# A change to a kernel

A Trainium2 kernel in raw Bass. Each change is traced through the code before it is run; then its result is given, and at the end why.

## The inputs

From the reference program:

~~~python
kernel_name = 'mk_recurrent_d2_jaxref_r8_4bae57'
~~~

The reference program's inputs, by name, type and shape:

~~~text
L0_attn_x: float32 [16, 512, 128]
L0_attn_Wq: float32 [128, 1024]
L0_attn_Wkv: float32 [128, 64]
L0_attn_null_kv: float32 [64]
L0_attn_Wout: float32 [1024, 128]
L0_ffn_w_gate: int32 [384, 128]
L0_ffn_w_up: int32 [384, 128]
L0_ffn_w_down: int32 [128, 384]
L1_attn_W_qkv: float32 [128, 384]
L1_attn_b_qkv: float32 [384]
L1_attn_W_proj: float32 [128, 128]
L1_attn_b_proj: float32 [128]
L1_ffn_Win: float32 [128, 64]
L1_ffn_bin_: float32 [64]
L1_ffn_W1: float32 [64, 16]
L1_ffn_b1: float32 [64, 16]
L1_ffn_W2: float32 [64, 16]
L1_ffn_b2: float32 [64]
L1_ffn_Wout: float32 [64, 128]
L1_ffn_bout: float32 [128]
~~~

## The kernel

This version passes the check below. Parts that the changes do not touch are left out, as marked.

~~~python
from contextlib import ExitStack
import numpy as np
import concourse.bass as bass
from concourse import mybir
F32 = mybir.dt.float32
F32R = mybir.dt.float32r
BF16 = mybir.dt.bfloat16
I32 = mybir.dt.int32
ALU = mybir.AluOpType
ACT = mybir.ActivationFunctionType
P = 128
B, T, D = 16, 512, 128
NB = T // P
H = 16
NG = 4
GH = H // NG
D0 = 64
D1 = D // H
HID = 384
NHID = HID // P
M1, IN1 = 64, 16
NE = M1 * IN1 // P
EPS = 1e-5
CHAIN = (10, 15)
RING = 6
NEG = -1e30
DEQ = 1.0 / 127.0
RES = {}
# ... lines 29 to 34 left out
NRES = _at
STG = {"wq": (0, 2048), "qk": (2048, 3072), "sel": (3072, 4096), "exp": (4096, 5120)}
NSTG = 5120
ST2 = {"nullsel": (0, 1024), "null": (1024, 1088)}
NST2 = 1088
KOFF = (0, 512, 1024, 896)
def kw(kb):
    return T - P * kb
def units(layer, *heads):
    return [((kind, layer, h, u), 0.6) for u in range(3) for kind, h in heads]
def first_half():
    s = [(("ln", 0), 2), (("xt", 0), 3), (("kv",), 2), (("vs",), 2), (("prep0", 0), 2), (("prep0", 1), 2), (("prep0", 2), 2)]
    s += units(0, ("sm", 0)) + [(("prep0", 3), 2), (("gate", 0), 1), (("up", 0), 1)]
    s += units(0, ("sm", 1)) + [(("gate", 1), 1), (("up", 1), 1)]
    s += units(0, ("sm", 2)) + [(("gate", 2), 1), (("up", 2), 1)] + units(0, ("sm", 3))
    s += [(("max", 0, 0), 1), (("down",), 3), (("mt", 0, 0), 1), (("prep0", 4), 1)]
    for g in range(NG):
        h, more = GH * g, g + 1 < NG
        s += units(0, ("st", h), ("sm", h + 4)) if more else units(0, ("st", h))
        if more:
            s += [(("prep0", h + 5), 1)]
        s += units(0, ("st", h + 1), ("sm", h + 5)) if more else units(0, ("st", h + 1))
        if more:
            s += [(("prep0", h + 6), 1)]
        s += [(("av0", h // 2), 2.5)]
        s += units(0, ("st", h + 2), ("sm", h + 6)) if more else units(0, ("st", h + 2))
        if more:
            s += [(("prep0", h + 7), 1)]
        s += units(0, ("st", h + 3), ("sm", h + 7)) if more else units(0, ("st", h + 3))
        if more:
            s += [(("max", 0, g + 1), 0.5)]
        s += [(("av0", h // 2 + 1), 2.5)]
        if more:
            s += [(("mt", 0, g + 1), 0.5)]
            if g + 2 < NG:
                s += [(("prep0", h + 8), 1)]
        s += [(("den", g), 2.5)]
    return s + [(("denc",), 1)]
def second_half():
    s = [(("lt",), 3), (("rt",), 2)] + [(("norm", p), 1) for p in range(H // 2)] + [(("out0",), 9), (("ln", 1), 4), (("xt", 1), 3)]
    s += [(("prep1", 0), 3), (("v1",), 2), (("s1",), 2), (("ex", 0), 1), (("ex", 1), 1)] + units(1, ("sm", 0))
    s += [(("ex", 2), 1), (("ex", 3), 1)] + units(1, ("sm", 1)) + [(("con", 0), 1), (("ex", 4), 1), (("ex", 5), 1)]
    s += units(1, ("sm", 2)) + [(("ex", 6), 1), (("ex", 7), 1)] + units(1, ("sm", 3))
    s += [(("max", 1, 0), 1), (("con", 1), 1), (("mt", 1, 0), 1), (("prep1", 1), 2), (("ffo",), 2)]
    for g in range(NG):
        h, more = GH * g, g + 1 < NG
        for j in range(GH):
            s += units(1, ("st", h + j), ("sm", h + GH + j)) if more else units(1, ("st", h + j))
        if more:
            s += [(("max", 1, g + 1), 1)]
        s += [(("av1", g), 3)]
        if more:
            s += [(("mt", 1, g + 1), 1)]
        if g + 2 < NG:
            s += [(("prep1", g + 2), 2)]
    return s + [(("tr", n), 1) for n in range(NB)] + [(("att",), 2), (("proj",), 2)]
def merged(first, second, until=0.97):
    at, t = [], 0
    total = sum(w for _, w in first)
    for stp, w in first:
        at.append((t, 0, len(at), stp))
        t += w
    t, k = 0, until * total / sum(w for _, w in second)
    for stp, w in second:
        at.append((t * k, 1, len(at), stp))
        t += w
    order = [stp for *_, stp in sorted(at)]
    for one, other in ((("lt",), ("gate", 0)), (("out0",), ("down",)), (("down",), ("ex", 0)), (("vs",), ("xt", 1)),
                       (("xt", 0), ("ln", 1)), (("lt",), ("max", 0, 0)), (("proj",), ("denc",))):
        assert order.index(one) < order.index(other), (one, other)
    return order
def bank_plan(steps):
    uses, order = [0] * 8, {}
    turns = {"st": 0, "sm": 0, "any": 0}
    def take(name, pool):
        if pool == "st":
            bank = turns[pool] % 3
        elif pool == "sm":
            bank = 3 + turns[pool] % 2
        elif pool == "any":
            bank = 5 + turns[pool] % 2
        else:
            bank = 7
        if pool in turns:
            turns[pool] += 1
        order[name] = (bank, uses[bank])
        uses[bank] += 1
    for st in steps:
        kind = st[0]
        if kind in ("st", "sm"):
            take(st, kind)
        elif kind == "prep1":
            take(("prep1", "q", st[1]), "any")
            take(("prep1", "k", st[1]), "any")
        elif kind == "den":
            if st[1] == 0:
                take(("den",), "sums")
        elif kind not in ("ln", "max", "denc"):
            take(st, "any")
    return order, uses
class Trip:
    def __init__(self, steps, full, banks, bank_filled, bank_drained):
        self.steps = steps
        self.unit, self.uses = bank_plan(steps)
        self.full, self.banks, self.bank_filled, self.bank_drained = full, banks, bank_filled, bank_drained
        self.missing = [0] * 8
    def _before(self, i, b):
        return 0 if isinstance(i, int) and i == 0 else i * self.full[b] - self.missing[b]
    def _plan(self, name):
        return self.unit[name[0] if isinstance(name[0], tuple) else name]
    def has(self, *name):
        return name in self.unit
    def bank(self, *name):
        return self.banks[self._plan(name)[0]]
    def filled(self, *name):
        return self.bank_filled[self._plan(name)[0]]
    def drained(self, *name):
        return self.bank_drained[self._plan(name)[0]]
    def nth(self, i, *name):
        b, k = self._plan(name)
        return self._before(i, b) + (k + 1)
    def after(self, i, *name):
        b, k = self._plan(name)
        return self._before(i, b) + (k + 2)
    def distinct(self, own, *names):
        last = {}
        for name in names:
            b, k = self.unit[name]
            if b != (self.unit[own][0] if own else None) and k >= self.unit[last.get(b, name)][1]:
                last[b] = name
        return last.values()
    def earlier(self, i, b):
        return self._before(i, b) + 1
def two_layers(nc, x_d, res_d, stg_d, st2_d, wout_d, wg_d, wu_d, wd_d, out_d):
    with ExitStack() as ctx:
        def sb(name, shape, dt=F32):
            return ctx.enter_context(nc.sbuf_tensor(name, shape, dt))
        def sem(name):
            return ctx.enter_context(nc.semaphore(name))
# ... lines 174 to 179 left out
        wout = sb("wout", [P, H // 2, P])
        wdown = sb("wdown", [P, NHID, P])
        null_out = sb("null_out", [P, P])
# ... lines 183 to 190 left out
        v0, s_null = sb("v0", [P, NB, D0]), sb("s_null", [P, H, NB])
        cut, cut1 = sb("cut", [P, 2, T], F32R), sb("cut1", [P, T], F32R)
        q_two, q_max = sb("q_two", [P, RING, T], F32R), sb("q_max", [P, RING, T], F32R)
        q1_st, k1_st = sb("q1_st", [P, 2, T], F32R), sb("k1_st", [P, T], F32R)
        k1_head = sb("k1_head", [P, 2 * GH, T], F32R)
        o0, o1 = sb("o0", [P, H // 2, T]), sb("o1", [P, NG, T])
        probs = sb("probs0", [P, GH, 1280]), sb("probs1", [P, GH, 1280])
        v1 = sb("v1", [P, NB, H * (D1 + 1) + 32 - (D1 + 1)])
# ... lines 199 to 205 left out
        rt_r, rt_f = cut1, k1_st[:].bitcast(F32)
        gated0, f1 = sb("gated0", [P, T]), sb("f1", [P, T])
        hg, hidden, pieces = f1, o1[:, 0:NHID], o1
        th = att_t = den_s
        s_parts, att = cut1[:], xn[:].rearrange("p n (h d) -> p n h d", h=H)
        g1 = xf
        rec1 = sb("rec1", [P, 2, H])
        masked = sb("masked", [P, 2, T], BF16)
        banks = [ctx.enter_context(nc.psum_tensor(f"bank{n}", [P, T], F32)) for n in range(8)]
        stage = probs[0][:].rearrange("p h c -> p (h c)")
        stage2 = o0[:].rearrange("p h c -> p (h c)")
        stage_i = o1[:].rearrange("p h c -> p (h c)").bitcast(I32)
        def R(name):
            return res[:, RES[name][0]:RES[name][1]]
        ident = R("ident")
        counts = {}
        def counting(name, per, half=0, step=1, base=0):
            s = sem(name)
            counts[s.name] = per, half, step, base
            return s
        def count(i, s, n):
            per, half, step, base = counts[s.name]
            return i * (per * step) + (n + base - half * per) * step
# ... lines 229 to 235 left out
        x1_made, out_made = counting("x1_made", 1, 1), counting("out_made", 1, 1)
        lead_made = counting("lead0_made", 2 + H), counting("lead1_made", 2 + 2 * NG, 1)
        parts_made = counting("parts0_made", NG), counting("parts1_made", NG, 1)
        q_top, q_rows = counting("q_top", H // 2, 0, 16), counting("q_rows", H // 2, 0, 16)
        q1_rows, k1_spread = counting("q1_rows", NG * GH, 1, 16), counting("k1_spread", H, 1, 16)
        p_arg_made, p_null_made = counting("p_arg_made", NG), counting("p_null_made", NG)
        probs_used = counting("probs_used", NG)
# ... lines 243 to 247 left out
        first, second = first_half(), second_half()
        both = merged(first, second)
        full = bank_plan(both)[1]
        trips = [Trip(s, full, banks, bank_filled, bank_drained)
                 for s in ([s for s, _ in first], both, [s for s, _ in second])]
        for trip in trips:
            trip.missing = [n - k for n, k in zip(full, trips[0].uses)]
        lead_of = {}
        for half in (first, second):
            n = 0
            for stp, _ in half:
                n += {"xt": 1, "kv": 1, "prep0": 1, "s1": 1, "prep1": 2}.get(stp[0], 0)
                lead_of[stp] = n
        cut_at = {}
# ... lines 262 to 265 left out
        def _(sp):
            sp.dma_start(res[:], res_d).then_inc(loads, 16)
            sp.dma_start(stage[:, 0:NSTG], stg_d).then_inc(loads, 16)
            sp.dma_start(stage2[:, 0:NST2], st2_d).then_inc(loads, 16)
            sp.dma_start(wout[:], wout_d.rearrange("(c p) n -> p c n", p=P)).then_inc(loads, 16)
            sp.dma_start(stage_i[:, 0:HID], wg_d).then_inc(loads, 16)
            sp.dma_start(stage_i[:, HID:2 * HID], wu_d).then_inc(loads, 16)
# ... lines 273 to 277 left out
            def trip_sp(i, trip):
                bank, filled, drained, nth, after, earlier = trip.bank, trip.filled, trip.drained, trip.nth, trip.after, trip.earlier
                for stp in trip.steps:
# ... lines 281 to 289 left out
                    elif kind == "prep0" and stp[1] % 2 == 1:
                        h = stp[1] - 1
                        r = h % RING
                        sp.wait_ge(drained("prep0", h + 1), after(i, "prep0", h + 1))
                        sp.sem_inc(passed, 1)
                        if h >= RING:
                            sp.wait_ge(drained("st", 0, h + 1 - RING, 2), after(i, "st", 0, h + 1 - RING, 2))
                            sp.sem_inc(passed, 1)
                        sp.dma_start(q_max[0:D0, r:r + 2, :].bitcast(F32), q_two[0:D0, r:r + 2, :].bitcast(F32)).then_inc(q_top, 16)
                    elif kind == "mt":
                        layer, g = stp[1:]
                        src = max_t[layer][:, g % 2, :].bitcast(F32)
                        sp.wait_ge(drained(stp), after(i, stp))
                        sp.sem_inc(passed, 1)
                        if layer == 0:
                            for e in range(2):
                                r = (GH * g + 2 * e) % RING
                                sp.dma_start(q_max[D0:D0 + 2, r:r + 2, :].bitcast(F32), src[16 * e:16 * e + 16]).then_inc(q_rows, 16)
                        else:
                            for j in range(GH):
                                sp.dma_start(q1_st[32 * j + 24:32 * j + 26, g % 2, :].bitcast(F32),
                                             src[8 * j:8 * j + 8]).then_inc(q1_rows, 16)
                    elif kind == "prep1":
                        g = stp[1]
                        sp.wait_ge(drained("prep1", "k", g), after(i, "prep1", "k", g))
                        sp.sem_inc(passed, 1)
                        if g >= 2:
# ... lines 317 to 348 left out
            def rstd_of(i, layer):
                pool.wait_ge(var_made[layer], count(i, var_made[layer], 1))
                nc.gpsimd.tensor_tensor(rstd[:], var_e[:], half_neg[:], ALU.pow).then_inc(rstd_made[layer], 1)
# ... lines 352 to 358 left out
        def _(act):
            def copy(out, in_):
                return nc.scalar.activation(out, in_, ACT.Copy)
# ... lines 362 to 364 left out
            def trip_act(i, trip):
                bank, filled, drained, nth, after, earlier = trip.bank, trip.filled, trip.drained, trip.nth, trip.after, trip.earlier
                for stp in trip.steps:
# ... lines 368 to 408 left out
                    elif kind == "st":
# ... lines 410 to 413 left out
                        elif layer == 1 and u == 0 and h >= GH:
                            act.wait_ge(filled("av1", h // GH - 1), nth(i, "av1", h // GH - 1))
                        pr = probs[layer][:, h % GH, :]
                        a, b = ((0, 512), (512, 1024), (1024, 1280))[u]
                        act.wait_ge(filled(stp), nth(i, stp))
                        ps = bank(stp)
                        nc.scalar.activation(pr[:, a:b], ps[:, 0:b - a], ACT.Exp, scale=scale).then_inc(drained(stp), 1)
                    elif kind == "gate":
                        act.wait_ge(filled(stp), nth(i, stp))
                        ps = bank(stp)
                        if stp[1] >= 1:
                            act.wait_ge(drained("gate", stp[1] - 1), after(i, "gate", stp[1] - 1))
                        nc.scalar.activation(th[:], ps[:], ACT.Tanh, scale=0.5).then_inc(th_made[0], 1)
                    elif kind == "down":
                        act.wait_ge(filled(stp), nth(i, stp))
                        ps = bank(stp)
                        nc.scalar.activation(th[:], ps[:], ACT.Tanh, scale=0.5).then_inc(th_made[0], 1)
                    elif kind == "av0":
                        act.wait_ge(filled(stp), nth(i, stp))
                        ps = bank(stp)
                        copy(o0[:, stp[1], :], ps[:]).then_inc(drained(stp), 1)
                    elif kind == "denc":
                        if trip.has("proj"):
                            act.wait_ge(out_made, count(i, out_made, 1))
                        act.wait_ge(filled("den"), nth(i, "den"))
                        ps = bank("den")
                        copy(den_s[:], ps[:]).then_inc(drained("den"), 1)
                    elif kind == "rt":
                        act.wait_ge(filled(stp), nth(i, stp))
                        ps = bank(stp)
                        copy(rt_r[:], ps[:])
                        copy(rt_f, ps[:]).then_inc(drained(stp), 1)
                    elif kind == "s1":
                        act.wait_ge(filled(stp), nth(i, stp))
                        ps = bank(stp)
                        nc.scalar.activation(s_parts, ps[:], ACT.Identity, bias=R("bin")).then_inc(lead_made[1], 1)
                    elif kind == "ex":
# ... lines 451 to 453 left out
                        if n == GH:
                            act.wait_ge(filled("con", 0), nth(i, "con", 0))
                        nc.scalar.activation(pieces[:, n % GH, :], ps[:], ACT.Relu, scale=R("w1")[:, n:n + 1],
                                                   bias=R("b1")[:, n:n + 1]).then_inc(drained(stp), 1)
# ... lines 458 to 460 left out
                    elif kind == "ffo":
                        act.wait_ge(drained(stp), after(i, stp))
                        nc.scalar.activation(th[:], f1[:], ACT.Tanh, scale=0.5).then_inc(th_made[1], 1)
                    elif kind == "av1":
                        act.wait_ge(filled(stp), nth(i, stp))
                        ps = bank(stp)
                        copy(o1[:, stp[1], :], ps[:]).then_inc(drained(stp), 1)
                    elif kind == "att":
                        act.wait_ge(filled(stp), nth(i, stp))
                        ps = bank(stp)
                        copy(att_t[:], ps[:]).then_inc(drained(stp), 1)
            trip_act(0, trips[0])
            with act.Fori(1, B) as i:
# ... lines 474 to 476 left out
        def _(dve):
# ... lines 478 to 480 left out
            def setup(ins):
                nonlocal n
                n += 1
                ins.then_inc(setup_b, 1)
                dve.wait_ge(setup_b, n)
            def stg(name):
                return stage[:, STG[name][0]:STG[name][1]]
            def cut_weights(lead, rest, full):
                setup(v.tensor_copy(lead, full))
                setup(v.tensor_tensor(rest, full, lead.bitcast(F32), ALU.subtract))
# ... lines 491 to 499 left out
                setup(v.tensor_reduce(R("vs")[:, D0 + h:D0 + h + 1], gated0[:, 0:D0], mybir.AxisListType.X, ALU.add))
# ... lines 501 to 508 left out
            def trip_dve(i, trip):
# ... lines 510 to 526 left out
                for stp in trip.steps:
# ... lines 528 to 539 left out
                    elif kind == "kv":
                        dve.wait_ge(lead_made[0], count(i, lead_made[0], lead_of[stp]))
                        ps = bank(stp)
                        v.tensor_tensor(k_rest[0:D0, :], ps[0:D0, :], k_lead[0:D0, :].bitcast(F32), ALU.subtract).then_inc(drained(stp), 1)
                    elif kind == "vs":
                        dve.wait_ge(filled(stp), nth(i, stp))
                        ps = bank(stp)[:].rearrange("p (n c) -> p n c", n=NB)
                        v.tensor_copy(v0[:], ps[:, :, 0:D0])
                        v.tensor_copy(s_null[:].rearrange("p h n -> p n h"), ps[:, :, D0:D0 + H]).then_inc(drained(stp), 1)
                    elif kind == "prep0":
                        h = stp[1]
                        dve.wait_ge(lead_made[0], count(i, lead_made[0], lead_of[stp]))
                        ps = bank(stp)
                        if h >= RING:
                            dve.wait_ge(drained("st", 0, h - RING, 2), after(i, "st", 0, h - RING, 2))
                            dve.wait_ge(q_top, count(i, q_top, (h - RING) // 2 + 1))
                        v.tensor_tensor(q_two[:, h % RING, :], ps[:], cut[:, cut_at[stp], :].bitcast(F32), ALU.subtract).then_inc(drained(stp), 1)
                    elif kind == "prep1":
                        g = stp[1]
                        if g >= 2:
                            dve.wait_ge(drained("st", 1, GH * (g - 2) + 3, 2), after(i, "st", 1, GH * (g - 2) + 3, 2))
                        for n, (which, dst) in enumerate((("q", q1_st[:, g % 2, :]), ("k", k1_st[:]))):
                            dve.wait_ge(lead_made[1], count(i, lead_made[1], lead_of[stp] - 1 + n))
                            if g >= 1 and n == 1:
                                dve.wait_ge(k1_spread, count(i, k1_spread, GH * g))
                            v.scalar_tensor_tensor(dst, bank("prep1", which, g)[:], R("bqk")[:, NG * n + g:NG * n + g + 1],
                                                   cut1[:].bitcast(F32), ALU.add, ALU.subtract).then_inc(drained("prep1", which, g), 1)
                    elif kind == "sm":
                        layer, h, u = stp[1:]
                        dve.wait_ge(filled(stp), nth(i, stp))
                        ps = bank(stp)
                        out = masked[:, trip.unit[stp][0] - 3]
                        dve.sem_inc(passed, 1)
                        for qb in ((3,), (2, 0), (1,))[u]:
                            w, at = P * (qb + 1), (384 if qb == 0 else 0)
                            last = v.tensor_tensor_reduce(out[:, at:at + w], ps[:, at:at + w], R("maskq")[:, T - w:T], 1.0, -3e38,
                                                          ALU.add, ALU.max, rowmax[layer][:, h % GH, qb:qb + 1])
                        last.then_inc(drained(stp), 1)
                    elif kind == "max":
                        layer, g = stp[1:]
                        dve.wait_ge(drained("sm", layer, GH * g + 3, 2), after(i, "sm", layer, GH * g + 3, 2))
                        if layer == 0:
                            sn = s_null[:, GH * g:GH * g + GH, :]
                            v.tensor_tensor(rowmax[layer][:], rowmax[layer][:], sn, ALU.max).then_inc(dve_chain[layer], 1)
                            dve.wait_ge(dve_chain[layer], count(i, dve_chain[layer], next(chained[layer])))
                            mp = max_parts[0][:, g % 2, :].rearrange("p (e c h n) -> p c e (h n)", e=2, c=2, h=2)
# ... lines 586 to 610 left out
                    elif kind == "lt":
# ... lines 612 to 624 left out
                        rt = rt_in[:]
                        v.tensor_copy(rt[:, :, 0:H].bitcast(F32R), rec[:].rearrange("p h n -> p n h")).then_inc(dve_chain[1], 1)
                        dve.wait_ge(dve_chain[1], count(i, dve_chain[1], next(chained[1])))
                        v.tensor_tensor(rt[:, :, H:2 * H], rec[:].rearrange("p h n -> p n h"), rt[:, :, 0:H], ALU.subtract)
                        v.tensor_tensor(rt[:, :, 2 * H:3 * H], rec[:].rearrange("p h n -> p n h"),
                                                     p_null[:].rearrange("p h n -> p n h"), ALU.mult).then_inc(rt_made, 1)
                    elif kind == "norm":
                        dve.wait_ge(filled(stp), nth(i, stp))
                        ps = bank(stp)
                        v.tensor_tensor(o0[:, stp[1], :], ps[:], o0[:, stp[1], :], ALU.mult).then_inc(drained(stp), 1)
                    elif kind == "out0":
                        dve.wait_ge(filled(stp), nth(i, stp))
                        v.scalar_tensor_tensor(gated0[:], gated0[:], 0.5, bank(stp)[:], ALU.mult, ALU.mult).then_inc(drained(stp), 1)
                        dve.wait_ge(drained(stp), after(i, stp))
                        dve.wait_ge(x_reloaded, count(i, x_reloaded, 1))
                        v.tensor_tensor(x1_t[:].rearrange("p n d -> p (n d)"), x1_t[:].rearrange("p n d -> p (n d)"), gated0[:],
                                        ALU.add).then_inc(x1_made, 1)
# ... lines 642 to 694 left out
        def _(pe):
# ... lines 696 to 702 left out
            def trip_pe(i, trip):
                bank, filled, drained, nth, after, earlier = trip.bank, trip.filled, trip.drained, trip.nth, trip.after, trip.earlier
                def three(ps, w_lead, w_rest, x_l, x_r):
                    mm(ps, w_lead, x_l, start=True, stop=False)
                    mm(ps, w_rest, x_l, start=False, stop=False)
                    return mm(ps, w_lead, x_r, start=False, stop=True)
                for stp in trip.steps:
# ... lines 710 to 742 left out
                    elif kind == "sm":
# ... lines 744 to 748 left out
                        else:
                            g, j = h // GH, h % GH
                            pe.wait_ge(drained("prep1", "q", g), after(i, "prep1", "q", g))
                            pe.wait_ge(k1_spread, count(i, k1_spread, GH * (g + 1)))
                            q, k = q1_st[:, g % 2, :], k1_head[:, h % (2 * GH), :]
# ... lines 754 to 764 left out
                        nc.tensor.transpose(ps[0:2 * GH * NB, 0:P], max_parts[layer][:, g % 2, :], ident).then_inc(filled(stp), 1)
                    elif kind == "st":
                        layer, h, u = stp[1:]
                        if h % GH == 0 and u == 0:
                            g = h // GH
                            if layer == 0:
                                pe.wait_ge(q_top, count(i, q_top, 2 * g + 2))
                                pe.wait_ge(q_rows, count(i, q_rows, 2 * g + 2))
                            else:
                                pe.wait_ge(q1_rows, count(i, q1_rows, GH * (g + 1)))
# ... lines 775 to 799 left out
                                last = mm(ps[:, P * n:P * n + P], hidden[:, c, P * n:P * n + P], wdown[:, c], start=c == 0, stop=c == NHID - 1)
                        last.then_inc(filled(stp), 1)
                    elif kind == "av0":
                        p = stp[1]
                        pe.wait_ge(drained("st", 0, 2 * p + 1, 2), after(i, "st", 0, 2 * p + 1, 2))
                        if p == 0:
                            for name in trip.distinct(stp, ("vs",)):
                                pe.wait_ge(drained(name), after(i, name))
                        pe.wait_ge(drained(stp), nth(i, stp))
                        ps = bank(stp)
                        for kb in range(NB):
                            for c in range(2):
                                pr = probs[0][:, (2 * p + c) % GH, KOFF[kb]:KOFF[kb] + kw(kb)]
                                last = mm(ps[D0 * c:D0 * c + D0, P * kb:T], v0[:, kb, :], pr, start=kb == 0, stop=kb == NB - 1,
                                          skip_group_check=True)
                        last.then_inc(filled(stp), 1)
                    elif kind == "den":
                        g = stp[1]
                        if g == 0:
                            pe.wait_ge(drained("den"), nth(i, "den"))
                        ps = bank("den")
                        for kb in range(NB):
# ... lines 822 to 828 left out
                            pe.sem_inc(filled("den"), 1)
# ... lines 830 to 843 left out
                    elif kind == "norm":
# ... lines 845 to 847 left out
                        pe.wait_ge(drained(stp), nth(i, stp))
                        mm(bank(stp)[:], sel[:, stp[1]], rt_r[:], start=True, stop=True).then_inc(filled(stp), 1)
                    elif kind == "out0":
                        for name in trip.distinct(stp, ("norm", H // 2 - 2), ("norm", H // 2 - 1)):
                            pe.wait_ge(drained(name), after(i, name))
                        pe.wait_ge(drained(stp), nth(i, stp))
                        ps = bank(stp)
                        for n in range(NB):
                            c = slice(P * n, P * n + P)
                            for p in range(H // 2):
                                mm(ps[:, c], o0[:, p, c], wout[:, p, :], start=p == 0, stop=False)
                            last = mm(ps[:, c], rt_f[:, c], null_out[:], start=False, stop=True)
                        last.then_inc(filled(stp), 1)
                    elif kind == "v1":
                        pe.wait_ge(drained(stp), nth(i, stp))
                        ps = bank(stp)
# ... lines 864 to 866 left out
                    elif kind == "s1":
                        pe.wait_ge(drained(stp), nth(i, stp))
                        mm(bank(stp)[:], R("win"), xf[:], start=True, stop=True).then_inc(filled(stp), 1)
                    elif kind == "ex":
                        if stp[1] == 0:
                            for name in trip.distinct(stp, ("s1",)):
                                pe.wait_ge(drained(name), after(i, name))
                        pe.wait_ge(drained(stp), nth(i, stp))
                        mm(bank(stp)[:], spread[:, stp[1]], s_parts, start=True, stop=True).then_inc(filled(stp), 1)
                    elif kind == "con":
                        half = stp[1]
# ... lines 878 to 891 left out
                            last = mm(ps[:, P * n:P * n + P], g1[:, P * n:P * n + P], R("wo1"), start=True, stop=True)
                        last.then_inc(filled(stp), 1)
                    elif kind == "av1":
                        g = stp[1]
                        pe.wait_ge(drained("st", 1, GH * g + 3, 2), after(i, "st", 1, GH * g + 3, 2))
                        if g == 0:
                            for name in trip.distinct(stp, ("v1",)):
                                pe.wait_ge(drained(name), after(i, name))
                        pe.wait_ge(drained(stp), nth(i, stp))
                        ps = bank(stp)
                        for kb in range(NB):
                            for j in range(GH):
                                pr = probs[1][:, j, KOFF[kb]:KOFF[kb] + kw(kb)]
                                last = mm(ps[32 * j:32 * j + 32, P * kb:T], v1[:, kb, (D1 + 1) * (GH * g + j):(D1 + 1) * (GH * g + j) + 32], pr, start=kb == 0, stop=kb == NB - 1,
                                          skip_group_check=True)
                        last.then_inc(filled(stp), 1)
                    elif kind == "tr":
                        n = stp[1]
                        if n == 0:
# ... lines 911 to 937 left out
def kernel(L0_attn_x, L0_attn_Wq, L0_attn_Wkv, L0_attn_null_kv, L0_attn_Wout, L0_ffn_w_gate, L0_ffn_w_up, L0_ffn_w_down,
# ... lines 939 to 945 left out
    part = np.arange(P)
    ident = np.eye(P, dtype=f)
    maskq = np.zeros((P, T), f)
# ... lines 949 to 967 left out
    vs = np.zeros((P, P), f)
# ... lines 969 to 986 left out
    mt = P // IN1
# ... lines 988 to 1013 left out
    aps = [nc.dram_tensor(f"{n}_dram", v.shape, mybir.dt.from_np(v.dtype), kind="ExternalInput").ap() for n, v in arrays.items()]
    out = nc.dram_tensor("out", (B, T, D), F32, kind="ExternalOutput").ap()
# ... lines 1016 to 1019 left out
~~~

## The check

Each version is built for the chip and then run in the instruction-level simulator with its race detector on. The run must end, and the outputs must be finite and agree with the reference within bounds. A version can fail by a data race, a semaphore race, a deadlock, NaN or inf, wrong values, a read of memory that it has not written, or a refusal by the build. The simulator fills memory that was never written with NaN and refuses most reads of bytes that still belong to an earlier tile.

## Change 1, to the kernel above

~~~diff
--- before.py
+++ after.py
@@ -40,66 +40,78 @@
 KOFF = (0, 512, 1024, 896)
 def kw(kb):
     return T - P * kb
+ROOM = {"ln0": 2, "xt0": 2, "kv": 1, "vs": 1, "prep0": 0.8, "sm0": 0.6, "st0": 0.6, "gate": 1, "up": 1, "down": 3, "max0": 1,
+        "mt0": 0.5, "av0": 1, "den": 2.5, "denc": 1,
+        "lt": 3, "rt": 2, "norm": 1, "out0": 1, "ln1": 6, "xt1": 3, "prep1": 3, "v1": 2, "s1": 2, "ex": 1, "con": 1, "ffo": 2,
+        "sm1": 0.6, "st1": 0.6, "max1": 1, "mt1": 1, "av1": 1, "tr": 1, "att": 2, "proj": 2}
+UNTIL = 0.97
+def room(stp):
+    return ROOM[stp[0]] if stp[0] in ROOM else ROOM[f"{stp[0]}{stp[1]}"]
 def units(layer, *heads):
-    return [((kind, layer, h, u), 0.6) for u in range(3) for kind, h in heads]
+    return [(kind, layer, h, u) for u in range(3) for kind, h in heads]
+def spread_over(a, b, until):
+    at = []
+    for which, steps, end in ((0, a, 1), (1, b, until)):
+        t, total = 0, sum(room(stp) for stp in steps)
+        for stp in steps:
+            at.append((t / total * end, which, len(at), stp))
+            t += room(stp)
+    return [stp for *_, stp in sorted(at)]
 def first_half():
-    s = [(("ln", 0), 2), (("xt", 0), 3), (("kv",), 2), (("vs",), 2), (("prep0", 0), 2), (("prep0", 1), 2), (("prep0", 2), 2)]
-    s += units(0, ("sm", 0)) + [(("prep0", 3), 2), (("gate", 0), 1), (("up", 0), 1)]
-    s += units(0, ("sm", 1)) + [(("gate", 1), 1), (("up", 1), 1)]
-    s += units(0, ("sm", 2)) + [(("gate", 2), 1), (("up", 2), 1)] + units(0, ("sm", 3))
-    s += [(("max", 0, 0), 1), (("down",), 3), (("mt", 0, 0), 1), (("prep0", 4), 1)]
+    s = [("ln", 0), ("xt", 0), ("kv",), ("vs",), ("prep0", 0), ("prep0", 1), ("prep0", 2)]
+    s += units(0, ("sm", 0)) + [("prep0", 3), ("gate", 0), ("up", 0)]
+    s += units(0, ("sm", 1)) + [("gate", 1), ("up", 1)]
+    s += units(0, ("sm", 2)) + [("gate", 2), ("up", 2)] + units(0, ("sm", 3))
+    s += [("max", 0, 0), ("down",), ("mt", 0, 0), ("prep0", 4), ("prep0", 5)]
     for g in range(NG):
-        h, more = GH * g, g + 1 < NG
-        s += units(0, ("st", h), ("sm", h + 4)) if more else units(0, ("st", h))
+        h, p, more = GH * g, GH * g // 2, g + 1 < NG
+        a = units(0, ("st", h), ("st", h + 1)) + [("av0", p, 0), ("av0", p, 1)] + units(0, ("st", h + 2), ("st", h + 3))
         if more:
-            s += [(("prep0", h + 5), 1)]
-        s += units(0, ("st", h + 1), ("sm", h + 5)) if more else units(0, ("st", h + 1))
+            b = units(0, ("sm", h + 4)) + [("prep0", h + 6)] + units(0, ("sm", h + 5)) + [("prep0", h + 7)]
+            a = spread_over(a, b + units(0, ("sm", h + 6)) + units(0, ("sm", h + 7)), 1) + [("max", 0, g + 1)]
+        s += a + [("av0", p + 1, 0), ("av0", p + 1, 1)]
         if more:
-            s += [(("prep0", h + 6), 1)]
-        s += [(("av0", h // 2), 2.5)]
-        s += units(0, ("st", h + 2), ("sm", h + 6)) if more else units(0, ("st", h + 2))
+            s += [("mt", 0, g + 1)]
+        if g + 2 < NG:
+            s += [("prep0", h + 8)]
+        s += [("den", g)]
+        if g + 2 < NG:
+            s += [("prep0", h + 9)]
+    return s + [("denc",)]
+def second_half():
+    s = [("lt",), ("rt",), ("norm", 0)]
+    for p in range(1, H // 2):
+        s += [("norm", p), ("out0", p - 1)]
+    s += [("out0", H // 2 - 1), ("ln", 1), ("xt", 1)]
+    s += [("prep1", 0), ("v1",), ("s1",), ("ex", 0), ("ex", 1)] + units(1, ("sm", 0))
+    s += [("ex", 2), ("ex", 3)] + units(1, ("sm", 1)) + [("con", 0), ("ex", 4), ("ex", 5)]
+    s += units(1, ("sm", 2)) + [("ex", 6), ("ex", 7)] + units(1, ("sm", 3))
+    s += [("max", 1, 0), ("con", 1), ("mt", 1, 0), ("prep1", 1), ("ffo",)]
+    for g in range(NG):
+        h, n, more = GH * g, GH * g + GH, g + 1 < NG
+        s += units(1, ("st", h))
         if more:
-            s += [(("prep0", h + 7), 1)]
-        s += units(0, ("st", h + 3), ("sm", h + 7)) if more else units(0, ("st", h + 3))
-        if more:
-            s += [(("max", 0, g + 1), 0.5)]
-        s += [(("av0", h // 2 + 1), 2.5)]
-        if more:
-            s += [(("mt", 0, g + 1), 0.5)]
-            if g + 2 < NG:
-                s += [(("prep0", h + 8), 1)]
-        s += [(("den", g), 2.5)]
-    return s + [(("denc",), 1)]
-def second_half():
-    s = [(("lt",), 3), (("rt",), 2)] + [(("norm", p), 1) for p in range(H // 2)] + [(("out0",), 9), (("ln", 1), 4), (("xt", 1), 3)]
-    s += [(("prep1", 0), 3), (("v1",), 2), (("s1",), 2), (("ex", 0), 1), (("ex", 1), 1)] + units(1, ("sm", 0))
-    s += [(("ex", 2), 1), (("ex", 3), 1)] + units(1, ("sm", 1)) + [(("con", 0), 1), (("ex", 4), 1), (("ex", 5), 1)]
-    s += units(1, ("sm", 2)) + [(("ex", 6), 1), (("ex", 7), 1)] + units(1, ("sm", 3))
-    s += [(("max", 1, 0), 1), (("con", 1), 1), (("mt", 1, 0), 1), (("prep1", 1), 2), (("ffo",), 2)]
-    for g in range(NG):
-        h, more = GH * g, g + 1 < NG
-        for j in range(GH):
-            s += units(1, ("st", h + j), ("sm", h + GH + j)) if more else units(1, ("st", h + j))
-        if more:
-            s += [(("max", 1, g + 1), 1)]
-        s += [(("av1", g), 3)]
-        if more:
-            s += [(("mt", 1, g + 1), 1)]
+            s += units(1, ("st", h + 1), ("sm", n)) + units(1, ("st", h + 2), ("sm", n + 1), ("sm", n + 2)) + units(1, ("sm", n + 3))
+            s += [("max", 1, g + 1)] + units(1, ("st", h + 3)) + [("mt", 1, g + 1)]
+        else:
+            s += units(1, ("st", h + 1)) + units(1, ("st", h + 2)) + units(1, ("st", h + 3))
         if g + 2 < NG:
-            s += [(("prep1", g + 2), 2)]
-    return s + [(("tr", n), 1) for n in range(NB)] + [(("att",), 2), (("proj",), 2)]
-def merged(first, second, until=0.97):
-    at, t = [], 0
-    total = sum(w for _, w in first)
-    for stp, w in first:
-        at.append((t, 0, len(at), stp))
-        t += w
-    t, k = 0, until * total / sum(w for _, w in second)
-    for stp, w in second:
-        at.append((t * k, 1, len(at), stp))
-        t += w
-    order = [stp for *_, stp in sorted(at)]
-    for one, other in ((("lt",), ("gate", 0)), (("out0",), ("down",)), (("down",), ("ex", 0)), (("vs",), ("xt", 1)),
+            s += [("prep1", g + 2)]
+        s += [("av1", g, 0), ("av1", g, 1)]
+    return s + [("tr", n) for n in range(NB)] + [("att",), ("proj",)]
+def merged(first, second):
+    order = spread_over(first, second, UNTIL)
+    kept = []
+    while order:
+        stp = order.pop(0)
+        kept.append(stp)
+        if stp[0] in ("av0", "av1") and stp[2] == 0:
+            end = order.index(stp[:2] + (1,))
+            beside = [x for x in order[:end] if x[0] in ("st", "sm", "ln", "max", "out0", "den")]
+            held = [x for x in order[:end] if x not in beside]
+            order[:end + 1] = beside + [stp[:2] + (1,)] + held
+    order = kept
+    for one, other in ((("lt",), ("gate", 0)), (("out0", H // 2 - 1), ("down",)), (("out0", H // 2 - 1), ("den", 0)), (("down",), ("ex", 0)), (("vs",), ("xt", 1)),
                        (("xt", 0), ("ln", 1)), (("lt",), ("max", 0, 0)), (("proj",), ("denc",))):
         assert order.index(one) < order.index(other), (one, other)
     return order
@@ -108,9 +120,9 @@
     turns = {"st": 0, "sm": 0, "any": 0}
     def take(name, pool):
         if pool == "st":
-            bank = turns[pool] % 3
+            bank = turns[pool] % 2
         elif pool == "sm":
-            bank = 3 + turns[pool] % 2
+            bank = 2 + turns[pool] % 3
         elif pool == "any":
             bank = 5 + turns[pool] % 2
         else:
@@ -126,9 +138,12 @@
         elif kind == "prep1":
             take(("prep1", "q", st[1]), "any")
             take(("prep1", "k", st[1]), "any")
-        elif kind == "den":
+        elif kind in ("den", "out0"):
             if st[1] == 0:
-                take(("den",), "sums")
+                take((kind,), "sums")
+        elif kind in ("av0", "av1"):
+            if st[2] == 0:
+                take(st[:2], "any")
         elif kind not in ("ln", "max", "denc"):
             take(st, "any")
     return order, uses
@@ -210,7 +225,6 @@
         s_parts, att = cut1[:], xn[:].rearrange("p n (h d) -> p n h d", h=H)
         g1 = xf
         rec1 = sb("rec1", [P, 2, H])
-        masked = sb("masked", [P, 2, T], BF16)
         banks = [ctx.enter_context(nc.psum_tensor(f"bank{n}", [P, T], F32)) for n in range(8)]
         stage = probs[0][:].rearrange("p h c -> p (h c)")
         stage2 = o0[:].rearrange("p h c -> p (h c)")
@@ -249,13 +263,13 @@
         both = merged(first, second)
         full = bank_plan(both)[1]
         trips = [Trip(s, full, banks, bank_filled, bank_drained)
-                 for s in ([s for s, _ in first], both, [s for s, _ in second])]
+                 for s in (first, both, second)]
         for trip in trips:
             trip.missing = [n - k for n, k in zip(full, trips[0].uses)]
         lead_of = {}
         for half in (first, second):
             n = 0
-            for stp, _ in half:
+            for stp in half:
                 n += {"xt": 1, "kv": 1, "prep0": 1, "s1": 1, "prep1": 2}.get(stp[0], 0)
                 lead_of[stp] = n
         cut_at = {}
@@ -428,10 +442,10 @@
                         act.wait_ge(filled(stp), nth(i, stp))
                         ps = bank(stp)
                         nc.scalar.activation(th[:], ps[:], ACT.Tanh, scale=0.5).then_inc(th_made[0], 1)
-                    elif kind == "av0":
-                        act.wait_ge(filled(stp), nth(i, stp))
-                        ps = bank(stp)
-                        copy(o0[:, stp[1], :], ps[:]).then_inc(drained(stp), 1)
+                    elif kind == "av0" and stp[2] == 1:
+                        p = stp[1]
+                        act.wait_ge(filled("av0", p), nth(i, "av0", p))
+                        copy(o0[:, p, :], bank("av0", p)[:]).then_inc(drained("av0", p), 1)
                     elif kind == "denc":
                         if trip.has("proj"):
                             act.wait_ge(out_made, count(i, out_made, 1))
@@ -461,10 +475,10 @@
                     elif kind == "ffo":
                         act.wait_ge(drained(stp), after(i, stp))
                         nc.scalar.activation(th[:], f1[:], ACT.Tanh, scale=0.5).then_inc(th_made[1], 1)
-                    elif kind == "av1":
-                        act.wait_ge(filled(stp), nth(i, stp))
-                        ps = bank(stp)
-                        copy(o1[:, stp[1], :], ps[:]).then_inc(drained(stp), 1)
+                    elif kind == "av1" and stp[2] == 1:
+                        g = stp[1]
+                        act.wait_ge(filled("av1", g), nth(i, "av1", g))
+                        copy(o1[:, g, :], bank("av1", g)[:]).then_inc(drained("av1", g), 1)
                     elif kind == "att":
                         act.wait_ge(filled(stp), nth(i, stp))
                         ps = bank(stp)
@@ -568,11 +582,10 @@
                         layer, h, u = stp[1:]
                         dve.wait_ge(filled(stp), nth(i, stp))
                         ps = bank(stp)
-                        out = masked[:, trip.unit[stp][0] - 3]
                         dve.sem_inc(passed, 1)
                         for qb in ((3,), (2, 0), (1,))[u]:
                             w, at = P * (qb + 1), (384 if qb == 0 else 0)
-                            last = v.tensor_tensor_reduce(out[:, at:at + w], ps[:, at:at + w], R("maskq")[:, T - w:T], 1.0, -3e38,
+                            last = v.tensor_tensor_reduce(ps[:, at:at + w], ps[:, at:at + w], R("maskq")[:, T - w:T], 1.0, -3e38,
                                                           ALU.add, ALU.max, rowmax[layer][:, h % GH, qb:qb + 1])
                         last.then_inc(drained(stp), 1)
                     elif kind == "max":
@@ -632,10 +645,11 @@
                         dve.wait_ge(filled(stp), nth(i, stp))
                         ps = bank(stp)
                         v.tensor_tensor(o0[:, stp[1], :], ps[:], o0[:, stp[1], :], ALU.mult).then_inc(drained(stp), 1)
-                    elif kind == "out0":
-                        dve.wait_ge(filled(stp), nth(i, stp))
-                        v.scalar_tensor_tensor(gated0[:], gated0[:], 0.5, bank(stp)[:], ALU.mult, ALU.mult).then_inc(drained(stp), 1)
-                        dve.wait_ge(drained(stp), after(i, stp))
+                    elif kind == "out0" and stp[1] == H // 2 - 1:
+                        dve.wait_ge(filled("out0"), nth(i, "out0"))
+                        v.scalar_tensor_tensor(gated0[:], gated0[:], 0.5, bank("out0")[:], ALU.mult,
+                                               ALU.mult).then_inc(drained("out0"), 1)
+                        dve.wait_ge(drained("out0"), after(i, "out0"))
                         dve.wait_ge(x_reloaded, count(i, x_reloaded, 1))
                         v.tensor_tensor(x1_t[:].rearrange("p n d -> p (n d)"), x1_t[:].rearrange("p n d -> p (n d)"), gated0[:],
                                         ALU.add).then_inc(x1_made, 1)
@@ -800,19 +814,21 @@
                                 last = mm(ps[:, P * n:P * n + P], hidden[:, c, P * n:P * n + P], wdown[:, c], start=c == 0, stop=c == NHID - 1)
                         last.then_inc(filled(stp), 1)
                     elif kind == "av0":
-                        p = stp[1]
-                        pe.wait_ge(drained("st", 0, 2 * p + 1, 2), after(i, "st", 0, 2 * p + 1, 2))
-                        if p == 0:
-                            for name in trip.distinct(stp, ("vs",)):
+                        p, part = stp[1:]
+                        if p == 0 and part == 0:
+                            for name in trip.distinct(("av0", p), ("vs",)):
                                 pe.wait_ge(drained(name), after(i, name))
-                        pe.wait_ge(drained(stp), nth(i, stp))
-                        ps = bank(stp)
-                        for kb in range(NB):
+                        if part == 0:
+                            pe.wait_ge(drained("st", 0, 2 * p + 1, 2), after(i, "st", 0, 2 * p + 1, 2))
+                            pe.wait_ge(drained("av0", p), nth(i, "av0", p))
+                        ps = bank("av0", p)
+                        for kb in ((0, 3), (1, 2))[part]:
                             for c in range(2):
                                 pr = probs[0][:, (2 * p + c) % GH, KOFF[kb]:KOFF[kb] + kw(kb)]
-                                last = mm(ps[D0 * c:D0 * c + D0, P * kb:T], v0[:, kb, :], pr, start=kb == 0, stop=kb == NB - 1,
+                                last = mm(ps[D0 * c:D0 * c + D0, P * kb:T], v0[:, kb, :], pr, start=kb == 0, stop=kb == 2,
                                           skip_group_check=True)
-                        last.then_inc(filled(stp), 1)
+                        if part == 1:
+                            last.then_inc(filled("av0", p), 1)
                     elif kind == "den":
                         g = stp[1]
                         if g == 0:
@@ -848,16 +864,18 @@
                         pe.wait_ge(drained(stp), nth(i, stp))
                         mm(bank(stp)[:], sel[:, stp[1]], rt_r[:], start=True, stop=True).then_inc(filled(stp), 1)
                     elif kind == "out0":
-                        for name in trip.distinct(stp, ("norm", H // 2 - 2), ("norm", H // 2 - 1)):
-                            pe.wait_ge(drained(name), after(i, name))
-                        pe.wait_ge(drained(stp), nth(i, stp))
-                        ps = bank(stp)
+                        p = stp[1]
+                        pe.wait_ge(drained("norm", p), after(i, "norm", p))
+                        if p == 0:
+                            pe.wait_ge(drained("out0"), nth(i, "out0"))
+                        ps = bank("out0")
                         for n in range(NB):
                             c = slice(P * n, P * n + P)
-                            for p in range(H // 2):
-                                mm(ps[:, c], o0[:, p, c], wout[:, p, :], start=p == 0, stop=False)
-                            last = mm(ps[:, c], rt_f[:, c], null_out[:], start=False, stop=True)
-                        last.then_inc(filled(stp), 1)
+                            last = mm(ps[:, c], o0[:, p, c], wout[:, p, :], start=p == 0 and n == 0, stop=False, skip_group_check=True)
+                            if p == H // 2 - 1:
+                                last = mm(ps[:, c], rt_f[:, c], null_out[:], start=False, stop=True, skip_group_check=True)
+                        if p == H // 2 - 1:
+                            last.then_inc(filled("out0"), 1)
                     elif kind == "v1":
                         pe.wait_ge(drained(stp), nth(i, stp))
                         ps = bank(stp)
@@ -892,19 +910,21 @@
                             last = mm(ps[:, P * n:P * n + P], g1[:, P * n:P * n + P], R("wo1"), start=True, stop=True)
                         last.then_inc(filled(stp), 1)
                     elif kind == "av1":
-                        g = stp[1]
-                        pe.wait_ge(drained("st", 1, GH * g + 3, 2), after(i, "st", 1, GH * g + 3, 2))
-                        if g == 0:
-                            for name in trip.distinct(stp, ("v1",)):
+                        g, part = stp[1:]
+                        if g == 0 and part == 0:
+                            for name in trip.distinct(("av1", g), ("v1",)):
                                 pe.wait_ge(drained(name), after(i, name))
-                        pe.wait_ge(drained(stp), nth(i, stp))
-                        ps = bank(stp)
-                        for kb in range(NB):
+                        if part == 0:
+                            pe.wait_ge(drained("st", 1, GH * g + 3, 2), after(i, "st", 1, GH * g + 3, 2))
+                            pe.wait_ge(drained("av1", g), nth(i, "av1", g))
+                        ps = bank("av1", g)
+                        for kb in ((0, 3), (1, 2))[part]:
                             for j in range(GH):
+                                at = (D1 + 1) * (GH * g + j)
                                 pr = probs[1][:, j, KOFF[kb]:KOFF[kb] + kw(kb)]
-                                last = mm(ps[32 * j:32 * j + 32, P * kb:T], v1[:, kb, (D1 + 1) * (GH * g + j):(D1 + 1) * (GH * g + j) + 32], pr, start=kb == 0, stop=kb == NB - 1,
-                                          skip_group_check=True)
-                        last.then_inc(filled(stp), 1)
+                                last = mm(ps[32 * j:32 * j + 32, P * kb:T], v1[:, kb, at:at + 32], pr, start=kb == 0, stop=kb == 2, skip_group_check=True)
+                        if part == 1:
+                            last.then_inc(filled("av1", g), 1)
                     elif kind == "tr":
                         n = stp[1]
                         if n == 0:
~~~

### Trace

1. The diff, hunk by hunk.
 - Step lists lose weights. `ROOM`, `room` and `spread_over` place steps; `av0`, `av1` get parts 0 and 1, `out0` gets p = 0..7. `merged` pulls part 1 close to part 0.
 - `bank_plan`: `st` uses banks 0,1; `sm` 2,3,4; `any` 5,6; `out0` joins `den` on bank 7.
 - `masked` goes. Trips and `lead_of` take bare steps.
 - ACT copies `av0`/`av1` at part 1.
 - DVE `sm` writes its result into `ps`; DVE `out0` acts at p = 7.
 - PE: `av0`, `av1` split into kb (0,3) and (1,2); `out0` accumulates per p in bank 7.

2. Names. `take((kind,), "sums")` gives `("den",)` and `("out0",)`; `nth(i, "out0")` looks up `("out0",)`. `take(st[:2], "any")` gives `("av0", p)`, matching `filled("av0", p)`. Every kind resolves in `ROOM`, for example `ln0`, `xt1`, `sm0`. `prep0` runs 0..5, then 6,7,8,9, then 10,11,12,13, then 14,15: sixteen in order, so `lead_of` reaches 2+16.

3. Times. The first half sums to 118.4, the second to 139.6, so second-half times scale by 114.848/139.6 = 0.8227. Group starts in the first half are 28.5, 54.1, 79.7, 103.7. `out0` 7 falls at 16.5, before `down` 23.4 and `den` 0 at 50.8. `down` precedes `ex` 0 at 30.4; `vs` 5 precedes `xt` 1 at 22.2; `proj` 113.2 precedes `denc` 117.4. `lt` at 0 precedes `gate` 0 at 11. The assertions hold.

4. Does the regrouping in `merged` invert a dependency? Each window is checked.
 - `av0` 0, 35.9–37.5: `sm` units and `con` 0 (36.7), held to just after; `ex` 4 comes later, at 37.52.
 - `av0` 1, 47.5–48.5: empty.
 - `av0` 2, 61.5–63.1: layer-1 `st` 3 units and `mt` (63.02) held; `mt` follows the `st` anyway.
 - `av0` 3 and 4: only `st`/`sm`.
 - `av0` 5, 98.7–99.7: `av1` 2 part 0 (99.05) held; part 1 (99.87) then follows it.
 - `av1` 0, 66.3–67.1: `st`/`sm`. `av1` 1: step 6.
 - `av1` 3, 106.62–107.44: `st` 13 unit 2 goes first, `av0` 6 part 0 is held behind. Then `tr` 0 (108.26) is held past `av0` 6 part 1.
 - `av0` 7, 112.9–113.9: `proj` held, still before `denc`.
 No `sm` crosses its `prep`, no `st` crosses its `mt`, and no `den` crosses an `av0`.

5. Forward waits. All engines walk one order, but DVE at `prep0` 6 waits `drained("st", 0, 0, 2)`. Inside a group, `prep0` h+6 has fraction 1.8/8.8 = 0.2045 and `st` h unit 2 has 2.4/9.2 = 0.261, so the awaited step now comes after the waiting one. Can PE or ACT need DVE between them? In trip 0 they are adjacent: ACT makes the lead, PE issues `st`, and ACT drains it. In the merged trip for h=0 the interval is 32.7–33.5 and holds `sm` 1,0,2 (33.07). Its bank was used three `sm` steps earlier, by `sm` 0,4,2 at 31.5, which DVE drains before `prep0` 6. For h=4 the interval 58.3–59.1 holds `sm` 1,6,2 (58.74), whose third predecessor is also before 58.3. With only two `sm` banks the first predecessor but one would also be earlier. Both clear.

6. For h=8: `prep0` 14 at 83.90, `av1` 1 part 0 at 83.914, `st` 0,8,2 at 84.7, `av1` part 1 at 84.74. `av1` part 0 waits for its `any` bank. The sequence there is `prep1` q 3, k 3 (81.45), `prep0` 14, `av1` 1, so the bank's previous user is k 3, drained by DVE before it stalls. Its other wait, `st` 1,7,2, is drained by ACT earlier. `st` 0,8,2 then issues and frees DVE. This one is tight, yet it completes.

7. Bank 7 counters. Full uses are 2, trip 0 uses 1, so `missing` = 1 and `_before` = 2i−1. At i=1 `out0` waits drained ≥ 2: the initial one plus trip 0's `denc`. `den` waits ≥ 3, after DVE's `out0` drain. At i=15: 30 and 31. In the last trip i=16, `out0` waits 32 = 1+1+15·2. DVE and ACT both increment this semaphore, but PE's `den` waits for DVE's increment and ACT waits for PE's fill, so the increments are ordered.

8. `out0` accumulation. Only p=0,n=0 has start. The Trainium skill's "PSUM — Partial Sum Buffer" says that clears written bits over the whole 2 KiB bank in the written quadrants, here all four. n=1..3 then overwrite at p=0 and p=1..7 add. Would `den` write in between? `out0` 7 precedes it. Each p waits `drained("norm", p)`, the DVE write of `o0[:, p]`. Only p=7 increments filled, and the same page says matmuls complete in program order, so DVE reads a finished bank. The later ACT rewrite of `o0` follows a fill that PE issues after these reads.

9. `av0`/`av1` order 0,3,1,2: kb=0 starts and covers all 512 columns, separately on the 64-row halves or 32-row quadrants; the others add. Part 1 alone signals, and nothing else uses that physical bank before ACT drains it. Part 0's wait on the last interleaved `st` (2p+1, or 4g+3) covers earlier ones because ScalarE is FIFO. ACT's layer-1 wait on `av1` g−1 still has part 1 before the next group's `st`.

10. In-place `sm`: fp32 to PSUM, one PSUM input and one SBUF input, legal for VectorE. Unit 1 writes 0:384 then 384:512, disjoint, max width 512. PE waits for drained from the last one, and VectorE is FIFO. Seeding does not matter: the old output was scratch and the next use of the bank is a fresh product. Does bank reuse pair DVE with another engine? `sm` banks 2..4 are disjoint from `st` banks 0,1.

11. Rings. The DMA for heads 6,7 waits `st` 1 unit 2, which follows `st` 0 unit 2. `mt` g+1 rows follow `av0` of the whole group, so old slot readers are done. `max` follows its last `sm` (4g+3,2) in both halves; layer-1 `prep1` g+2 follows `st` 4g+3.

12. Left out: lines 262–265 (`cut_at`), parts of `trip_act`, `trip_pe`, and `den`'s flags; unchanged, not judged.

13. Weighing. No fault is found. The riskiest new access is the eight-part accumulation in bank 7, closed by `pe.wait_ge(drained("out0"), nth(i, "out0"))` and the order assertion before `den` 0. The next risk is DVE's forward wait at `prep0` 14, closed by the bank parity in step 6. The forecast is a pass.

Verdict before the run: it passes the check (chance of passing: 83 in 100).

### Result

The version failed with a semaphore race.

~~~text
SemaphoreRace: SP (I-75) increments semaphore 131:q_top from 32 to 48 and is not ordered after PE (I-3077)'s wait for it >= 32, which can be met by SP (I-65) (incremented it to 16), SP (I-68) (incremented it to 32) and also by SP (I-68) (incremented it to 32) and this update: on hardware the wait may pass after either.
~~~

## Trying a fix

The message says that SP's third `q_top` increment, 32 to 48, is unordered after PE's wait for 32, which counts only the first two. That wait is `count(i, q_top, 2 * g + 2)` at `st` 0. The diff now lists `("prep0", 5)` before group 0. Its DMA for heads 4 and 5 has h = 4 < `RING`, so it awaits no `st`, and nothing orders the three completions. Likewise `("prep0", h + 9)` now precedes the next group: before `st` 4 and `st` 8 there are five and seven DMAs, where PE counts four and six; before `st` 12 all eight are counted. PE must count every DMA issued by then: 3, 5, 7, 8. Mending the wait keeps the new step order, which moving `prep0` back would undo.

~~~diff
--- before.py
+++ after.py
@@ -783,5 +783,5 @@
                             g = h // GH
                             if layer == 0:
-                                pe.wait_ge(q_top, count(i, q_top, 2 * g + 2))
+                                pe.wait_ge(q_top, count(i, q_top, min(2 * g + 3, H // 2)))
                                 pe.wait_ge(q_rows, count(i, q_rows, 2 * g + 2))
                             else:
~~~

PE will wait for 48, 80, 112 and 128 in the first trip. The next DMAs, for heads 6, 10 and 14, wait for the drains of `st` 1, 5 and 9, which follow those waits. The added DMAs need at most `st` 3 or `st` 7 of the previous group, so no cycle appears. `q_rows` still counts exactly its `mt` DMAs. The remaining risk is another fault behind this one, perhaps in left-out lines; a pass is likely. Chance of passing: 75 in 100.

The patched version passed the check.

The pass confirms that the counts 48, 80, 112 and 128 cure the race without a deadlock; no run tested the later groups' counts alone, and the patched version was not run on a chip. Before groups 0, 1 and 2, PE now also waits for a DMA whose rows only the next group's `st` reads, which is more order than the data needs; that `st` reads `q_max` is inferred from its waits, since its matmul lines are left out. Counting every DMA was not the only way: by the rule below, SP could instead wait for the counted increments before it issues the extra DMA, which no run tried. DVE's `q_top` wait needs no mending, since the `st` drain awaited before it follows PE's wait.

## Why change 1 failed

The rule, from the message and the order it tests: an increment that a wait does not count is safe when it is ordered after the wait, or after the increments that the wait counted. Before the change, `prep0` 5 followed the units of `st` 0, so the DMA behind `drained("prep0", 5)` came after PE's wait.

A chip is exposed too: the Trainium skill's "DMA: Bandwidth & Descriptors" says early completions of a later DMA can fill the count before an earlier one lands. `q_max` rows could then be stale; how wide that window is was not measured.

The trace in hindsight. Step 11 checked the rings for slot reuse only: "The DMA for heads 6,7 waits `st` 1 unit 2". That check covers the bytes, not the semaphore. No step counted `q_top`, although `.then_inc(q_top, 16)`, the DVE wait and `pe.wait_ge(q_top, count(i, q_top, 2 * g + 2))` are all printed. Step 2 wrote down "`prep0` runs 0..5" and used it only for `lead_of`. Counting the odd `prep0` steps before each group's first `st`, beside `2 * g + 2`, would have shown the race.

Step 7 asked the right question, whether increments are ordered, but only for bank 7. Step 5 quoted DVE's `st` wait at `prep0` 6 and passed over the `q_top` wait directly below it. Step 13's "No fault is found" therefore does not stand.

To carry over. When a schedule change moves a step that increments a shared semaphore, by a DMA or otherwise, or a step that waits for one, list the increments and waits in the new order and check that each increment beyond a wait's value is ordered after that wait, or after the increments that it counts, separately from whether the buffer slot is free.
